# A change to a kernel

A Trainium2 kernel in raw Bass. Each change is traced through the code before it is run; then its result is given, and at the end why.

## The inputs

The reference program's inputs, by name, type and shape:

~~~text
L0_attn_x: float32 [2, 1024, 256]
L0_attn_norm_w: float32 [256]
L0_attn_norm_b: float32 [256]
L0_attn_x_proj_w: float32 [256, 256]
L0_attn_dt_proj_w: float32 [256, 128]
L0_attn_dt_proj_b: float32 [256]
L0_attn_A_log: float32 [256, 64]
L0_attn_D_param: float32 [256]
L0_attn_out_proj_w: float32 [256, 256]
L0_ffn_gate_w: float32 [64, 256]
L0_ffn_gate_bias: float32 [64]
L0_ffn_w_up_shared: float32 [256, 512]
L0_ffn_w_down_shared: float32 [512, 256]
L0_ffn_w1_experts: float32 [64, 256, 128]
L0_ffn_w2_experts: float32 [64, 128, 256]
~~~

## The kernel

This version passes the check below. Parts that the changes do not touch are left out, as marked.

~~~python
import numpy as np
import concourse.bass as bass
from concourse import mybir
from contextlib import ExitStack
P = 128
T = 2048
NBATCH = 2
L = T // NBATCH
D = 256
N = 64
RANK = 128
PERIOD = 64
EXPERTS, TOPK, GROUPS, TOPG = 64, 6, 8, 4
INTER, SHARED = 128, 512
SCALE = 2.5
EPS = 1e-5
BIG = 1e30
TT = T // P
BLK = 8
CH = D // BLK
PAIRS = CH // 2
SL = NBATCH * PAIRS
GRP = 8
PRE = 1
NPRE = PRE * SL
LATE = (BLK - 1) * SL + 7
COMB = 9
MBUF = 3
NPAIR = 80
SLOTS = SL // 2 * (BLK - 1 - PRE)
REST = 8
FIRST = 2
DEFER = 0
NMT = 2 * NPAIR
NXT = NMT
DLEAD, GLEAD, ULEAD = 2, 4, 3
SUB = 4
NPK = 4
NGS = 4
GSLEAD = 8
YPART = {1: (0, 6), 3: (6, 11), 5: (11, 16)}
assert LATE == (BLK - 1) * SL + GSLEAD - 1 and NMT >= (T * TOPK + EXPERTS * (P - 1)) // P
PARTS = 3
ROWS = PARTS * 2 * SUB
RING = 12
def state_space_and_experts(nc, x, xprojT, dtT, vecs, A_l, outT, gateT, gbias, w_up, w_down, w_exp, out):
    f32, bf16 = mybir.dt.float32, mybir.dt.bfloat16
    i32, u32 = mybir.dt.int32, mybir.dt.uint32
    ALU, ACT, AX = mybir.AluOpType, mybir.ActivationFunctionType, mybir.AxisListType
    ctx = ExitStack()
    with ctx:
        def sb(name, shape, dt=f32):
            return ctx.enter_context(nc.sbuf_tensor(name, shape, dt))
        def sem(name):
            return ctx.enter_context(nc.semaphore(name))
        pk_d = nc.dram_tensor("pk_d", (NBATCH * D // (2 * SUB), P, 512), bf16, kind="Internal").ap()
        xg_d = nc.dram_tensor("xg_d", (NXT * P, D), f32, kind="Internal").ap()
        xs_d = nc.dram_tensor("xs_d", (T, D), f32, kind="Internal").ap()
        yg_d = nc.dram_tensor("yg_d", (NMT * P, D), f32, kind="Internal").ap()
        g_d = nc.dram_tensor("g_d", (D, NBATCH, L), f32, kind="Internal").ap()
        ys_d = nc.dram_tensor("ys_d", (D, NBATCH, L), f32, kind="Internal").ap()
        map_d = nc.dram_tensor("map_d", (2 * P, 1), u32, kind="Internal").ap()
        X = sb("X", [P, TT, D])
        XN = sb("XN", [P, TT, D])
        xnT = sb("xnT", [P, 2, T])
        vec = sb("vec", [P, 2, 4])
        wn = sb("wn", [P, TT, TOPK])
# ... lines 68 to 73 left out
        CB = sb("CB", [P, NBATCH, PERIOD, 32])
        H = sb("H", [P, 2 * GRP, L])
        U = sb("U", [P, 4, L])
        GS = sb("GS", [P, 2, L])
        PK = sb("PK", [P, NPK, 512], bf16)
        sel = sb("sel", [P, SUB, P], bf16)
        YS = sb("YS", [P, 2, P])
        XG = sb("XG", [P, MBUF, 2, D])
        WE = sb("WE", [P, MBUF, 2, 2 * INTER + D])
        W1 = WE[:, :, :, 0:2 * INTER].rearrange("p a u (k i) -> p a u k i", k=2)
        W2 = WE[:, :, :, 2 * INTER:]
        XT = sb("XT", [P, 2, 2, P])
        RL = sb("RL", [P, 2, P])
        AS = sb("AS", [P, 2, P])
        YO = sb("YO", [P, MBUF, 2, D])
        ps = ctx.enter_context(nc.psum_tensor("ps", [P, 8, 512], f32))
        xn2T = H[:, 0:4, :].rearrange("p (h b) t -> p h (b t)", h=2)
        dpre = H[:, 4:6, :].rearrange("p b t -> p (b t)")
        Wproj = H[:, 6, 0:768].rearrange("p (k m) -> p k m", k=2)
        Wdt = H[:, 6, 768:1024]
        Wgate = U[:, 3, 0:128].rearrange("p (k m) -> p k m", k=2)
        XN2 = H[:, 8:12, :].rearrange("p a (b c) -> p (a b) c", c=D)
        flat = lambda a: a.rearrange("p a t -> p (a t)").bitcast(bf16).rearrange("p (a t) -> p a t", t=L)
        z_t = [U[:, 0, :], H[:, 7, :], U[:, 3, :], H[:, 7, :]]
        e_t = [U[:, 1, :], H[:, 14, :], U[:, 2, :], H[:, 14, :]]
        upper = lambda a: a.bitcast(bf16).rearrange("p (t two) -> p t two", two=2)[:, :, 1]
        u_t = [H[:, 13, :], H[:, 15, :]]
        l_t = [H[:, 8, :], H[:, 10, :]]
        prt3 = [flat(GS[:, :, :]), flat(H[:, 11:13, :])]
        prt = [flat(H[:, 9:10, :]), YO[:, 0:2, :, :].rearrange("p m u d -> p (m u d)").bitcast(bf16)
# ... lines 104 to 112 left out
        sc = U[:, 2, :]
# ... lines 114 to 116 left out
        OH = [H[:, 8 + k // 2, k % 2 * 512:(k % 2 + 1) * 512].bitcast(bf16) for k in range(TOPK)]
        pos = H[:, 11, :]
        tot = H[:, 12, :]
        rc = H[:, 13, :]
        small = H[:, 14, 0:832]
        weighted = [U[:, 1, :], U[:, 3, :], U[:, 2, :]]
        setup = XT[:, :, :, :].rearrange("p u k t -> p (u k t)")
        tri = setup[:, 0:64]
        iota_e = setup[:, 64:128]
# ... lines 126 to 136 left out
        w_in = sem("w_in")
# ... lines 138 to 152 left out
        job_done = sem("job_done")
# ... lines 154 to 156 left out
        act_evac = sem("act_evac")
        dve_evac = sem("dve_evac")
        proj_mm = sem("proj_mm")
        a_exp = sem("a_exp")
        z_ready = sem("z_ready")
        exp_ready = sem("exp_ready")
        ln_ready = sem("ln_ready")
        dt_done = sem("dt_done")
        g_done = sem("g_done")
        first_t = sem("first_part_of_dt")
        first_g = sem("first_part_of_g")
        rest_t = sem("rest_of_dt")
        rest_g = sem("rest_of_g")
        second_t = sem("second_part_of_dt")
        second_g = sem("second_part_of_g")
        split_t = sem("split_of_dt")
        split_g = sem("split_of_g")
        xn2_ready = sem("xn2_ready")
        oh_sc = sem("oh_sc")
        wn_summed = sem("wn_summed")
        pos_ready = sem("pos_ready")
        parts_stored = sem("parts_stored")
        oh_ready = sem("oh_ready")
# ... lines 180 to 183 left out
        slots_ready = sem("slots_ready")
        scattered = sem("scattered")
        chain = sem("chain")
# ... lines 187 to 226 left out
        def row(n):
            return WE[:, n % RING // 4, n % 4 // 2, n % 2 * D:(n % 2 + 1) * D]
        def at_least_0(value):
            return max(value, 0) if isinstance(value, int) else value
        def vector_tile(i):
            return i < NPRE or i >= LATE or i % 4 == 3
        def on_gpsimd(it, c):
            return not vector_tile(it * SL + c) if isinstance(it, int) else c % 4 != 3
        def by_gpsimd(it, c):
            if isinstance(it, int):
                return sum(not vector_tile(i) for i in range(it * SL + c))
            return (it - PRE) * (SL // 4 * 3) + c // 4 * 3 + min(c % 4, 3)
        def by_vector(it, c):
            if isinstance(it, int):
                return sum(vector_tile(i) for i in range(it * SL + c))
            return NPRE + (it - PRE) * (SL // 4) + c // 4
        def by_dma(it, c):
            if isinstance(it, int):
                return sum(not vector_tile(i) and i % 2 == 0 for i in range(it * SL + c))
            return (it - PRE) * (SL // 2) + (c + 1) // 2
        def by_act(it, c):
            if isinstance(it, int):
                return sum(not vector_tile(i) and i % 4 == 1 for i in range(it * SL + c))
            return (it - PRE) * (SL // 4) + (c + 2) // 4
        def dma_slot(c):
            return c // 2 % NGS
        def act_slot(c):
            return c // 4 % 2
        def g_rows_dma(it, c):
            return on_gpsimd(it, c) and c % 2 == 0
        def g_copy_act(it, c):
            return on_gpsimd(it, c) and c % 4 == 1
        def two_g(it, c):
            return isinstance(it, int) and (it * SL + c < NPRE or it * SL + c >= LATE)
        def half_g(it, c):
            return not two_g(it, c) and not on_gpsimd(it, c)
        def a_tile(c):
            return ps[:, 2 * (c % 2):2 * (c % 2) + 2, :].rearrange("p a c -> p (a c)")
        def copy_step(i, k):
            return {(NPRE + 1, 0): 28, (NPRE + 1, 1): 29, (NPRE + 5, 0): 30}.get((i, k), i - 8 + 2 * k)
        def copies(it, s):
            n = it * SL + s if isinstance(it, int) else 3 * SL + s
            return [(k, i - n + s) for i in range(n, n + 10) for k in range(2)
                    if NPRE <= i < LATE and i % 4 == 1 and copy_step(i, k) == n]
        def beyond(it, c):
            return isinstance(it, int) and it * SL + c >= BLK * SL
        PAIR_SLOT = [n for n in range(FIRST, SLOTS - 2) if (n - FIRST) % REST != REST - 1][:NPAIR]
        assert len(PAIR_SLOT) == NPAIR
        def pair_in(n):
            return PAIR_SLOT.index(n) if n in PAIR_SLOT else None
        def pairs_until(n):
            return sum(a <= n for a in PAIR_SLOT)
        block = ctx.enter_context(nc.Block())
        JOBS = ([(kind, 2 * g + h, who) for g in range(4) for kind, who in (("xn2T", "dve"), ("xnT", "act")) for h in range(2)]
                + [("dpre", q, "act") for q in range(3)] + [("dt", q, "dve") for q in range(2)]
                + [("dpre", 3, "act")] + [("dt", q, "dve") for q in range(2, 4)]
                + [("logit", q, "act") for q in range(2)] + [("B", q, "act") for q in range(4)]
                + [("C", q, "dve") for q in range(2)]
                + [("prefix", q, "act") for q in range(4)] + [("dt", q, "dve") for q in range(4, 8)])
        JN = {(k, q): n for n, (k, q, _) in enumerate(JOBS)}
        def bank_user(n):
            return n - 8 if n < 36 else n - 4
        def job_bank(n):
            return n % 8 if n < 36 else n - 36
        assert JN["prefix", 0] == 32 and JN["dt", 4] == 36 and [job_bank(JN["B", q]) for q in (2, 3)] == [4, 5]
        SH_FIRST, SH_LAST = 12, 24
        def shared_bank(step):
            return 4 + step % 2 if step < SH_LAST else 6
        def evac_no(n):
            return sum(1 for _, _, c in JOBS[:n + 1] if c == JOBS[n][2])
        @block.sync
        def _(sp):
            xv = x.rearrange("(k p) d -> p k d", p=P)
            for c in range(4):
                sp.dma_start(X[:, 4 * c:4 * c + 4, :], xv[:, 4 * c:4 * c + 4, :]).then_inc(s_x[c], 16)
            sp.dma_start(vec[:, :, :], vecs).then_inc(w_in, 16)
            sp.dma_start(Wgate, gateT).then_inc(w_in, 16)
            sp.dma_start(Wproj, xprojT).then_inc(w_in, 16)
            sp.dma_start(Wdt, dtT).then_inc(w_in, 16)
            sp.dma_start(Aneg[:, 0:P], A_l).then_inc(w_in, 16)
            sp.dma_start(wo[:, :, :], outT).then_inc(wend_in, 16)
            sp.dma_start(wup, w_up.rearrange("(k p) m -> p k m", p=P)).then_inc(wsh_in, 16)
# ... lines 309 to 313 left out
            def store_zeros(first, last):
                for c in range(first, last):
                    sp.dma_start(zr[:, 8 * c:8 * c + 8, :], zeros).then_inc(zeros_stored, 16)
# ... lines 317 to 322 left out
            def load_rates(block_no, b):
                sp.dma_start(Acur[:, b, :], Aneg[:, bass.ds(block_no * PAIRS, PAIRS)]).then_inc(s_acur[b], 16)
            def load_sub(block_no, q):
                sub = q // (PAIRS // SUB) * (D // (2 * SUB)) + q % (PAIRS // SUB)
                sp.dma_start(PK[:, q % NPK, :],
                             pk_d[bass.ds(block_no * (PAIRS // SUB) + sub, 1)].rearrange("s (c r) t -> (s r) c t", r=16))\
                    .then_inc(s_pk[q % NPK], 16)
            def load_g(block_no, c):
                b, pair = c // PAIRS % NBATCH, c % PAIRS
                for d2 in (1, 0):
                    sp.dma_start(gslot[dma_slot(c)][d2 * N:(d2 + 1) * N, :],
                                 g_d[bass.ds(block_no * CH + 2 * pair + d2, 1), b, :].broadcast_to((N, L)))\
                        .then_inc(s_gs[dma_slot(c)], 16)
# ... lines 336 to 372 left out
            def load_inputs(p):
                sp.dma_start(XG[:, p % MBUF, :, :],
                             xg_d[p * 2 * P:(p + 1) * 2 * P, :].rearrange("(u p) d -> p u d", p=P))\
                    .then_inc(s_mx[p % MBUF], 16)
            def experts_of(p):
                return [sp.value_load(emap[0:1, bass.ds(p * 2 + u, 1)], min_val=0, max_val=EXPERTS - 1)
                        for u in range(2)]
            def load_weights(es, p):
                for u in range(2):
                    sp.dma_start(WE[:, p % MBUF, u, :],
                                 w_exp[bass.ds(es[u], 1)].rearrange("e p n -> (e p) n")).then_inc(s_we[p % MBUF], 16)
            def store_group(F, blk, s):
                par = s // GRP % 2
                sp.wait_ge(y_evac, F + 1)
                b, half = (s // PAIRS), (s // GRP) % 2
                for d2 in range(2):
                    dst = ys_d.rearrange("(k w g q) b (r c) -> k w b q r g c", k=BLK, w=2, q=2, r=PERIOD)
                    dst = dst[bass.ds(blk, 1), half, b, d2].rearrange("k r g c -> (k r) g c")
                    src = YS[d2:P - 1 + d2:2, par, :].rearrange("r (g c) -> r g c", g=GRP)
                    sp.dma_start(dst, src).then_inc(s_ys[par], 16)
            def body(it, moe):
                for s in range(SL):
# ... lines 395 to 418 left out
                    if s % GRP == GRP - 1:
                        F = it * 4 + s // GRP - 1
# ... lines 421 to 468 left out
        def _(pool):
# ... lines 470 to 503 left out
            def scatter(n):
                k, t = n // TT, n % TT
                pool.indirect_dma_start(xg_d, bass.IndirectOffsetOnAxis(ap=slot[:, k, t:t + 1].bitcast(u32), axis=0),
                                        XN[:, t, :], None).then_inc(scattered, 16)
            def body(it):
                for s in range(SL):
                    c = s + GLEAD
                    if not beyond(it, c) and on_gpsimd(it, c):
                        rows = gslot[dma_slot(c)] if g_rows_dma(it, c) else GS[:, act_slot(c), :]
                        if g_rows_dma(it, c):
                            pool.wait_ge(s_gs[dma_slot(c)], (by_dma(it, c) - dma_slot(c)) * 32 // NGS + 32)
                        else:
                            pool.wait_ge(g_copied, 2 * by_act(it, c) + 2)
                        pool.wait_ge(scan_done, it * SL + c - 3)
                        b = c // PAIRS % NBATCH
                        nc.gpsimd.tensor_tensor(U[:, c % 4, :], rows, B2[:, b * L:(b + 1) * L],
                                                ALU.mult).then_inc(u_pool, 1)
                    i = it * SL + c - NPRE
                    if 0 <= i < 4 * (DEFER // 3) and i % 4 != 2:
                        scatter(TT * TOPK - DEFER + i // 4 * 3 + min(i % 4, 2))
            def weight(k):
                pool.wait_ge(oh_ready, TOPK)
                if k >= 2:
                    pool.wait_ge(wn_summed, k - 1)
                nc.gpsimd.tensor_tensor(weighted[k % 2], OH[k], sc, ALU.mult).then_inc(oh_sc, 1)
            for k in range(TOPK):
                weight(k)
            pool.wait_ge(slots_ready, 1)
            pool.wait_ge(zeros_stored, 16 * (NXT // 8 + 4))
            for n in range(TT * TOPK - DEFER):
                scatter(n)
# ... lines 535 to 539 left out
            for par in range(MBUF):
                pool.wait_ge(s_mo[par], 16 + 16 * len(range(par, NPAIR, MBUF)))
            for t in range(TT):
                for k in range(TOPK):
                    n = t * TOPK + k
                    pool.wait_ge(comb, at_least_0(n - RING + 1))
                    pool.indirect_dma_start(row(n), None, yg_d,
                                            bass.IndirectOffsetOnAxis(ap=slot[:, k, t:t + 1].bitcast(u32), axis=0))\
                        .then_inc(s_g[n % RING], 16)
        @block.scalar
        def _(act):
            act.wait_ge(stats_ready, 1)
            nc.scalar.activation(rstd[:, :, :], rtmp[:, :, :], ACT.Sqrt).then_inc(sqrt_ready, 1)
            for t in range(TT):
                act.wait_ge(xn_ready, t + 1)
                nc.scalar.activation(XN2[:, t, :], XN[:, t, :], ACT.Copy, scale=rstd[:, 1, t:t + 1]).then_inc(xn2_ready, 1)
            for q in range(8):
                act.wait_ge(job_done, JN["xnT", q] + 1)
                h, g4 = q % 2, q // 2
                nc.scalar.copy(xnT[:, h, 512 * g4:512 * g4 + 512], ps[:, job_bank(JN["xnT", q]), :])\
                    .then_inc(act_evac, 1)
            for q in range(4):
                n = JN["dpre", q]
                act.wait_ge(job_done, n + 1)
                nc.scalar.copy(dpre[:, 512 * q:512 * q + 512], ps[:, job_bank(n), :]).then_inc(act_evac, 1)
            def log_of_one_plus(q):
                act.wait_ge(exp_ready, q + 1)
                if q >= 2:
                    act.wait_ge(g_stored, 16 * 2)
                nc.scalar.activation(l_t[q % 2], e_t[q], ACT.Ln, bias=1.0).then_inc(ln_ready, 1)
            def exp_of(q):
                act.wait_ge(z_ready, q + 1)
                nc.scalar.activation(e_t[q], e_t[q], ACT.Exp).then_inc(exp_ready, 1)
            def first_part(q, kind):
                act.wait_ge(g_done if kind else dt_done, q + 1)
                if q >= 2:
                    act.wait_ge(parts_stored, 16 * 12)
                nc.scalar.copy(prt3[q % 2][:, 2 * kind, :], upper(l_t[q % 2] if kind else z_t[q]))\
                    .then_inc(first_g if kind else first_t, 1)
            def second_part(q, kind):
                act.wait_ge(rest_g if kind else rest_t, q + 1)
                nc.scalar.copy(prt3[q % 2][:, 2 * kind + 1, :], upper(u_t[q % 2] if kind else e_t[q]))\
                    .then_inc(second_g if kind else second_t, 1)
            exp_of(0)
            exp_of(1)
            log_of_one_plus(0)
            log_of_one_plus(1)
            first_part(0, 0)
            first_part(1, 0)
            first_part(0, 1)
            first_part(1, 1)
            for q in range(2):
                n = JN["logit", q]
                act.wait_ge(job_done, n + 1)
                nc.scalar.activation(U[:, 2, q * 512:(q + 1) * 512], ps[:, job_bank(n), :], ACT.Exp, scale=-1.0)\
                    .then_inc(act_evac, 1)
            second_part(0, 0)
            second_part(1, 0)
            second_part(0, 1)
            second_part(1, 1)
            act.wait_ge(w_in, 80)
            nc.scalar.activation(Aneg[:, 0:P], Aneg[:, 0:P], ACT.Exp).then_inc(a_exp, 1)
            for q in range(4):
                n = JN["B", q]
                act.wait_ge(job_done, n + 1)
                nc.scalar.copy(B2[:, 512 * q:512 * q + 512], ps[:, job_bank(n), :]).then_inc(act_evac, 1)
            act.wait_ge(wend_in, 16)
            for h in range(2):
                nc.scalar.activation(dwo[:, h, :], wo[:, h, :], ACT.Copy, scale=vec[:, h, 3:4]).then_inc(dwo_ready, 1)
            def shared_steps(first, last):
                for s in range(first, last):
                    q, i = s // 8, s % 8
                    bank = ps[:, shared_bank(s), :]
                    if i < 4:
                        n = 4 * q + i
                        act.wait_ge(up_mm, n + 1)
                        nc.scalar.activation(bank, bank, ACT.Relu).then_inc(up_relu, 1)
                        act.wait_ge(up_relu, n + 1)
                        nc.scalar.activation(hid[i], bank, ACT.Square).then_inc(up_sq, 1)
                    else:
                        t = 4 * q + i - 4
                        act.wait_ge(sh_mm, t + 1)
                        nc.scalar.copy(X[:, t, :], bank[:, 0:D]).then_inc(sh_copied, 1)
            shared_steps(0, SH_FIRST)
            for q in range(4):
                n = JN["prefix", q]
                act.wait_ge(job_done, n + 1)
                dst = pos if q < 2 else tot
                nc.scalar.copy(dst[:, 512 * (q % 2):512 * (q % 2) + 512], ps[:, job_bank(n), :]).then_inc(act_evac, 1)
            shared_steps(SH_FIRST, 20)
            exp_of(2)
            exp_of(3)
            shared_steps(20, 21)
            log_of_one_plus(2)
            log_of_one_plus(3)
            shared_steps(21, 22)
# ... lines 636 to 645 left out
            def decay(it, c):
                b, pair = c // PAIRS % NBATCH, c % PAIRS
                if pair == 0:
                    act.wait_ge(s_acur[b], (it + c // SL + 1) * 16)
                act.wait_ge(dt_bcast, it * SL + c + 1)
                nc.scalar.activation(a_tile(c), a_tile(c), ACT.Exp, scale=Acur[:, b, pair:pair + 1]).then_inc(a_ready, 1)
            def turn(h, b, first, last):
                yv = yT[:, h, b, :].rearrange("p (r c) -> p c r", r=PERIOD)[:, first:last, :]
                zv = xnT[:, h, b * L:(b + 1) * L].rearrange("p (c r) -> p c r", r=PERIOD)[:, first:last, :]
                nc.scalar.copy(zv, yv).then_inc(y_turned, 1)
            def evac_group(F, par):
                if isinstance(F, int) and F < 0:
                    return
                act.wait_ge(y_filled, F + 1)
                act.wait_ge(s_ys[par], at_least_0((F - par) * 16))
                nc.scalar.copy(YS[:, par, :], ps[:, 7, 0:P]).then_inc(y_evac, 1)
# ... lines 662 to 698 left out
            def outputs(p):
                act.wait_ge(moe_L2, p + 2)
                act.wait_ge(s_mo[p % MBUF], p // MBUF * 16 + 16)
                nc.scalar.copy(YO[:, p % MBUF, :, :].rearrange("p u d -> p (u d)"), ps[:, 6, :]).then_inc(moe_out, 1)
# ... lines 703 to 714 left out
        def _(dve):
            count = [0]
            def link(ins):
                count[0] += 1
                ins.then_inc(chain, 1)
                dve.wait_ge(chain, count[0])
            V = nc.vector
# ... lines 722 to 732 left out
            link(V.tensor_tensor(nwt[:, 0, :], nwt[:, 0, :], mv[:, :, 1], ALU.mult))
            V.tensor_scalar(rtmp[:, 1, :], nwt[:, 0, :], EPS, None, ALU.add).then_inc(stats_ready, 1)
            dve.wait_ge(sqrt_ready, 1)
            link(V.reciprocal(rstd[:, :, :], rstd[:, :, :]))
# ... lines 737 to 740 left out
            for k in range(TT):
                V.tensor_scalar(XN[:, k, :], X[:, k, :], mv[:, k, 0:1], rstd[:, 0, k:k + 1],
                                ALU.subtract, ALU.mult).then_inc(xn_ready, 1)
            dve.wait_ge(w_in, 80)
            for q in range(8):
                n = JN["xn2T", q]
                dve.wait_ge(job_done, n + 1)
                h, g4 = q % 2, q // 2
                V.tensor_scalar(xn2T[:, h, 512 * g4:512 * g4 + 512], ps[:, job_bank(n), :], vec[:, h, 0:1], vec[:, h, 1:2],
                                ALU.mult, ALU.add).then_inc(dve_evac, 1)
            def steps_of_two(h):
                two = (2 * h, 2 * h + 1)
                for q in two:
                    if q >= 2:
                        dve.wait_ge(first_t, q - 1)
                        dve.wait_ge(second_t, q - 1)
                    for c in range(2):
                        n = JN["dt", 2 * q + c]
                        dve.wait_ge(job_done, n + 1)
                        V.tensor_scalar(z_t[q][:, 512 * c:512 * c + 512], ps[:, job_bank(n), :], vec[:, h, 2:3], None, ALU.add)\
                            .then_inc(dve_evac, 1)
                    dve.wait_ge(dve_evac, evac_no(n))
                    V.scalar_tensor_tensor(e_t[q], z_t[q], -1.0, z_t[q], ALU.mult, ALU.min).then_inc(z_ready, 1)
                for q in two:
                    b = q % 2
                    dve.wait_ge(exp_ready, q + 1)
                    if q >= 2:
                        dve.wait_ge(second_g, q - 1)
                    link(V.tensor_scalar(u_t[b], e_t[q], 1.0, None, ALU.add))
                    link(V.scalar_tensor_tensor(u_t[b], u_t[b], -1.0, e_t[q], ALU.add, ALU.subtract))
                for q in two:
                    b = q % 2
                    dve.wait_ge(ln_ready, q + 1)
                    link(V.tensor_tensor(l_t[b], l_t[b], u_t[b], ALU.subtract))
                    V.scalar_tensor_tensor(z_t[q], z_t[q], 0.0, l_t[b], ALU.max, ALU.add).then_inc(dt_done, 1)
                    dve.wait_ge(dt_done, q + 1)
                for q in two:
                    b = q % 2
                    V.tensor_tensor(l_t[b], z_t[q], xn2T[:, h, b * L:(b + 1) * L], ALU.mult).then_inc(g_done, 1)
                for q in two:
                    V.tensor_tensor(e_t[q], z_t[q], upper(z_t[q]), ALU.subtract).then_inc(rest_t, 1)
                dve.wait_ge(g_done, 2 * h + 2)
                for q in two:
                    b = q % 2
                    V.tensor_tensor(u_t[b], l_t[b], upper(l_t[b]), ALU.subtract).then_inc(rest_g, 1)
                if h:
                    dve.wait_ge(parts_stored, 16 * 12)
                dve.wait_ge(rest_t, 2 * h + 2)
                for q in two:
                    V.tensor_tensor(prt[q % 2][:, 0, :], e_t[q], upper(e_t[q]), ALU.subtract).then_inc(split_t, 1)
                dve.wait_ge(rest_g, 2 * h + 2)
                for q in two:
                    b = q % 2
                    V.tensor_tensor(prt[b][:, 1, :], u_t[b], upper(u_t[b]), ALU.subtract).then_inc(split_g, 1)
            steps_of_two(0)
            dve.wait_ge(act_evac, evac_no(JN["logit", 1]))
            dve.wait_ge(bias_in, 16)
            dve.wait_ge(consts, 6)
            dve.wait_ge(split_g, 2)
            t8 = lambda a: a.rearrange("p (g e) -> p g e", e=8)
            t64 = lambda a: a.rearrange("p (t e) -> p t e", e=EXPERTS)
            g1, g2, g3, gs, pen = (small[:, 128 * n:128 * n + 128] for n in range(5))
            link(V.tensor_scalar(sc, sc, 1.0, None, ALU.add))
            link(V.reciprocal(sc, sc))
            dve.wait_ge(first_t, 2)
            dve.wait_ge(second_t, 2)
            link(V.tensor_tensor(t64(scb), t64(sc), bias_b.unsqueeze(1).broadcast_to((P, TT, EXPERTS)), ALU.add))
            dve.wait_ge(a_exp, 1)
            V.tensor_scalar(Aneg[:, 0:P], Aneg[:, 0:P], -1.0, None, ALU.mult).then_inc(aneg_ready, 1)
            V.memset(Aneg[:, P:], 0.0).then_inc(aneg_ready, 1)
            bc8 = lambda a: a.unsqueeze(2).broadcast_to((P, P, 8))
# ... lines 812 to 845 left out
            for k in range(TOPK):
                V.tensor_tensor(t64(OH[k]), iob, idf[:, :, k:k + 1].broadcast_to((P, TT, EXPERTS)),
                                ALU.is_equal).then_inc(oh_ready, 1)
            for k in range(TOPK):
                dve.wait_ge(oh_sc, k + 1)
                V.tensor_reduce(wn[:, :, k], t64(weighted[k % 2]), AX.X, ALU.add).then_inc(wn_summed, 1)
            dve.wait_ge(wn_summed, TOPK)
            wsum = small[:, 640:656]
            link(V.tensor_reduce(wsum, wn[:, :, :], AX.X, ALU.add))
# ... lines 855 to 857 left out
            link(V.tensor_tensor(wn[:, :, :], wn[:, :, :], wsum.unsqueeze(2).broadcast_to((P, TT, TOPK)), ALU.mult))
            dve.wait_ge(act_evac, evac_no(JN["prefix", 3]))
            run = t64(rb)
            link(V.tensor_copy(run[:, 0, :], t64(tot)[:, 0, :]))
# ... lines 862 to 883 left out
            def summed(k, src):
                return V.tensor_reduce(rc[:, 256 + 16 * k:272 + 16 * k], t64(src), AX.X, ALU.add)
# ... lines 886 to 891 left out
            for b in range(2):
# ... lines 893 to 896 left out
                V.tensor_copy(cv[0:N, :, 0:511:34], cp[0:N, :, :])
                V.tensor_copy(cv[N:P, :, 1:512:34], cp[N:P, :, :]).then_inc(dve_evac, 1)
            dve.wait_ge(slots_ready, 1)
            steps_of_two(1)
            dve.wait_ge(split_g, 4)
            def product(it, c, k):
                b = c // PAIRS % NBATCH
                if two_g(it, c):
                    dve.wait_ge(g_bcast, 2 * by_vector(it, c) + 2)
                    V.tensor_tensor(U[:, c % 4, :].rearrange("p (a c) -> p a c", a=2), ps[:, 4:6, :],
                                    B2[:, b * L:(b + 1) * L].rearrange("p (a c) -> p a c", a=2), ALU.mult)\
                        .then_inc(g_used, 2)
                else:
                    dve.wait_ge(g_bcast, 2 * by_vector(it, c) + k + 1)
                    V.tensor_tensor(U[:, c % 4, 512 * k:512 * k + 512], ps[:, 4, :],
                                    B2[:, b * L + 512 * k:b * L + 512 * k + 512], ALU.mult).then_inc(g_used, 1)
            def scan(it, s):
                i = it * SL + s
                if i == GRP - 1:
                    dve.wait_ge(first_t, 4)
                if isinstance(it, int) and i == GRP:
                    dve.wait_ge(parts_stored, 16 * 24)
                    dve.wait_ge(g_stored, 16 * 4)
                if s % GRP == 0:
                    dve.wait_ge(y_filled, at_least_0(it * 4 + s // GRP - 1))
                if on_gpsimd(it, s):
                    dve.wait_ge(u_pool, by_gpsimd(it, s) + 3)
                else:
                    dve.wait_ge(g_used, 2 * by_vector(it, s) + 2)
                dve.wait_ge(a_ready, i + 1)
                V.tensor_tensor_scan(H[:, (s // GRP % 2) * GRP + s % GRP, :],
                                     a_tile(s), U[:, s % 4, :], 0.0, ALU.mult, ALU.add).then_inc(scan_done, 1)
            def body(it, moe):
                for s in range(SL):
                    scan(it, s)
                    if not beyond(it, s + 1) and half_g(it, s + 1):
                        product(it, s + 1, 1)
                    if not beyond(it, s + ULEAD) and not on_gpsimd(it, s + ULEAD):
                        product(it, s + ULEAD, 0)
                    if isinstance(it, int) and it == BLK - 1 and s >= COMB:
                        for n in range(TT * TOPK * (s - COMB) // (SL - COMB), TT * TOPK * (s - COMB + 1) // (SL - COMB)):
                            combine(n)
            def combine(n):
                t, k = n // TOPK, n % TOPK
                dve.wait_ge(s_g[n % RING], 16 * (n // RING + 1))
                if n:
                    dve.wait_ge(comb, n)
                else:
                    dve.wait_ge(x_again, 16)
                V.scalar_tensor_tensor(XN[:, t, :], row(n), wn[:, t, k:k + 1], XN[:, t, :], ALU.mult, ALU.add)\
                    .then_inc(comb, 1)
# ... lines 948 to 963 left out
        def _(pe):
            mm = nc.tensor.matmul
            def shared_step(s):
                q, i = s // 8, s % 8
                o = ps[:, shared_bank(s), :]
                if s > SH_LAST:
                    if i <= 4:
                        pe.wait_ge(up_sq, 4 * q + i)
                    else:
                        pe.wait_ge(sh_copied, 4 * q + i - 4)
                elif i < 2:
                    pe.wait_ge(sh_copied, at_least_0(4 * q - 2 + i + 1))
                elif i < 6:
                    pe.wait_ge(up_sq, 4 * q + i - 1)
                else:
                    pe.wait_ge(sh_copied, 4 * q + i - 5)
                if i < 4:
                    for k in range(2):
                        ins = nc.tensor.matmul(o, wup[:, k, i * P:(i + 1) * P], xnT[:, k, 512 * q:512 * q + 512],
                                               start=(k == 0), stop=(k == 1))
                    ins.then_inc(up_mm, 1)
                else:
                    pe.wait_ge(up_sq, 4 * q + 4)
                    for k in range(4):
                        nc.tensor.matmul(o[:, 0:D], hid[k][:, (i - 4) * P:(i - 3) * P], wdn[:, k, :],
                                         start=(k == 0), stop=False)
                    t = 4 * q + i - 4
                    pe.wait_ge(dwo_ready, 2)
                    for h in range(2):
                        nc.tensor.matmul(o[:, 0:D], xnT[:, h, t * P:(t + 1) * P], dwo[:, h, :], start=False, stop=False)
                    ins = nc.tensor.matmul(o[:, 0:D], ident[:, :], X[:, t, :], start=False, stop=True)
                    ins.then_inc(sh_mm, 1)
            for n, (kind, q, _) in enumerate(JOBS):
                if (kind, q) == ("prefix", 0):
                    pe.wait_ge(wsh_in, 32)
                    pe.wait_ge(act_evac, evac_no(JN["B", 3]))
                    for s in range(SH_FIRST):
                        shared_step(s)
                bank = ps[:, job_bank(n), :]
                last = bank_user(n)
                if n >= 8 and JOBS[last][2] == "act":
                    pe.wait_ge(act_evac, evac_no(last))
                elif n >= 8:
                    pe.wait_ge(dve_evac, evac_no(last))
                if kind in ("xnT", "xn2T"):
                    if n == 0:
                        pe.wait_ge(consts, 1)
                    src = XN if kind == "xnT" else XN2
                    h, g4 = q % 2, q // 2
                    pe.wait_ge(xn_ready if kind == "xnT" else xn2_ready, 4 * g4 + 4)
                    for j in range(4):
                        ins = nc.tensor.transpose(bank[:, j * P:(j + 1) * P], src[:, 4 * g4 + j, h * P:(h + 1) * P],
                                                  ident[:, :])
                elif kind == "logit":
                    if q == 0:
                        pe.wait_ge(act_evac, 8)
                    for j in range(8):
                        t = 8 * q + j
                        for k in range(2):
                            ins = mm(bank[:, j * 64:(j + 1) * 64], xnT[:, k, t * P:(t + 1) * P], Wgate[:, k, :],
                                     start=(k == 0), stop=(k == 1))
                elif kind in ("B", "C", "dpre"):
                    if (kind, q) == ("dpre", 0):
                        pe.wait_ge(w_in, 80)
                    pe.wait_ge(dve_evac, 2 * q + 2 if kind == "dpre" else 8)
                    m0 = {"dpre": 0, "B": P, "C": 2 * P}[kind]
                    for k in range(2):
                        if kind == "C":
# ... lines 1032 to 1036 left out
                elif kind == "dt":
                    h, tq = q // 4, q % 4
                    pe.wait_ge(act_evac, evac_no(JN["dpre", tq]))
                    ins = mm(bank, Wdt[:, h * P:(h + 1) * P], dpre[:, 512 * tq:512 * tq + 512], start=True, stop=True)
                else:
                    if q == 0:
                        pe.wait_ge(oh_ready, TOPK)
                        pe.wait_ge(consts, 6)
                    for k in range(TOPK):
                        ins = mm(bank, ltri if q < 2 else onesb, OH[k][:, 512 * (q % 2):512 * (q % 2) + 512],
                                 start=(k == 0), stop=(k == TOPK - 1))
                ins.then_inc(job_done, 1)
            for s in range(SH_FIRST, SH_LAST):
                shared_step(s)
            pe.wait_ge(dve_evac, evac_no(JN["dt", 7]))
            pe.wait_ge(sh_copied, SH_LAST // 2)
            def y_rows(F, s, first, last):
                b = s // PAIRS
                hb = H[:, (s // GRP % 2) * GRP:(s // GRP % 2) * GRP + GRP, :]\
                    .rearrange("p g (c r) -> p g c r", r=PERIOD)
                if first == 0:
                    pe.wait_ge(scan_done, (F + 1) * GRP)
                    pe.wait_ge(y_evac, F)
                for i in range(first, last):
                    for j in range(4):
                        o = ps[32 * j:32 * j + 32, 7, 0:P].rearrange("p (g c) -> p g c", g=GRP)
                        ins = mm(o, CB[:, b, 16 * j + i, :], hb[:, :, :, 16 * j + i], start=(i == 0), stop=(i == 15))
                if last == 16:
                    ins.then_inc(y_filled, 1)
            def parts_for(it, c):
                q = c // SUB
                pe.wait_ge(s_pk[q % NPK], (it * (SL // SUB // NPK) + q // NPK + 1) * 16)
            def spread(g, c, bank):
                return mm(ps[:, bank, :], sel[32 * g:32 * g + ROWS, c % SUB, :],
                          PK[32 * g:32 * g + ROWS, c // SUB % NPK, :], start=True, stop=True)
            def bcast_dt(it, c):
                parts_for(it, c)
                pe.wait_ge(scan_done, at_least_0(it * SL + c - 1))
                spread(0, c, 2 * (c % 2))
                spread(1, c, 2 * (c % 2) + 1).then_inc(dt_bcast, 1)
# ... lines 1077 to 1089 left out
            def bcast_ga(it, c, k):
                a = by_act(it, c)
                parts_for(it, c)
                if isinstance(it, int) and it * SL + c == NPRE + 1:
                    pe.wait_ge(g_used, 2 * NPRE)
                if k or not isinstance(a, int) or a:
                    pe.wait_ge(g_copied, 2 * a + k)
                spread(2 + k, c, 5).then_inc(ga_bcast, 1)
            def body(it, moe):
                for s in range(SL):
# ... lines 1100 to 1133 left out
                    F = it * 4 + s // GRP - 1
# ... lines 1135 to 1143 left out
            def second_layer(p, copied):
                pe.wait_ge(moe_sq, p + 1)
                pe.wait_ge(moe_xT, copied)
                for u in range(2):
                    ins = mm(ps[:, 6, u * D:(u + 1) * D], AS[:, u, :], W2[:, p % MBUF, u, :], start=True, stop=True)
                ins.then_inc(moe_L2, 1)
# ... lines 1150 to 1160 left out
            def project(t, h):
                return mm(ps[:, t % 7, 0:D], xnT[:, h, t * P:(t + 1) * P], wo[:, h, :], start=(h == 0), stop=(h == 1))
# ... lines 1163 to 1180 left out
def kernel(**inputs):
# ... lines 1182 to 1186 left out
    def rows(m):
        return m.reshape(2, P, -1).transpose(1, 0, 2)
# ... lines 1189 to 1204 left out
    args = [nc.dram_tensor(k, v.shape, mybir.dt.from_np(v.dtype), kind="ExternalInput").ap() for k, v in arrays.items()]
    args.append(nc.dram_tensor("out_dram", (T, D), mybir.dt.float32, kind="ExternalOutput").ap())
# ... lines 1207 to 1210 left out
~~~

## The check

Each version is built for the chip and then run in the instruction-level simulator with its race detector on. The run must end, and the outputs must be finite and agree with the reference within bounds. A version can fail by a data race, a semaphore race, a deadlock, NaN or inf, wrong values, a read of memory that it has not written, or a refusal by the build. The simulator fills memory that was never written with NaN and refuses most reads of bytes that still belong to an earlier tile.

## Change 1, to the kernel above

~~~diff
--- before.py
+++ after.py
@@ -94,10 +94,10 @@
         Wgate = U[:, 3, 0:128].rearrange("p (k m) -> p k m", k=2)
         XN2 = H[:, 8:12, :].rearrange("p a (b c) -> p (a b) c", c=D)
         flat = lambda a: a.rearrange("p a t -> p (a t)").bitcast(bf16).rearrange("p (a t) -> p a t", t=L)
-        z_t = [U[:, 0, :], H[:, 7, :], U[:, 3, :], H[:, 7, :]]
-        e_t = [U[:, 1, :], H[:, 14, :], U[:, 2, :], H[:, 14, :]]
+        z_t = [U[:, 0, :], H[:, 7, :], H[:, 4, :], H[:, 5, :]]
+        e_t = [U[:, 1, :], H[:, 14, :], H[:, 6, :], H[:, 15, :]]
         upper = lambda a: a.bitcast(bf16).rearrange("p (t two) -> p t two", two=2)[:, :, 1]
-        u_t = [H[:, 13, :], H[:, 15, :]]
+        u_t = [H[:, 13, :], H[:, 15, :], H[:, 13, :], H[:, 14, :]]
         l_t = [H[:, 8, :], H[:, 10, :]]
         prt3 = [flat(GS[:, :, :]), flat(H[:, 11:13, :])]
         prt = [flat(H[:, 9:10, :]), YO[:, 0:2, :, :].rearrange("p m u d -> p (m u d)").bitcast(bf16)
@@ -119,7 +119,8 @@
         tot = H[:, 12, :]
         rc = H[:, 13, :]
         small = H[:, 14, 0:832]
-        weighted = [U[:, 1, :], U[:, 3, :], U[:, 2, :]]
+        weighted = [U[:, 1, :], U[:, 3, :]]
+        weighted_v = [GS[:, 0, :], GS[:, 1, :]]
         setup = XT[:, :, :, :].rearrange("p u k t -> p (u k t)")
         tri = setup[:, 0:64]
         iota_e = setup[:, 64:128]
@@ -158,6 +159,7 @@
         dve_evac = sem("dve_evac")
         proj_mm = sem("proj_mm")
         a_exp = sem("a_exp")
+        abs_ready = sem("abs_ready")
         z_ready = sem("z_ready")
         exp_ready = sem("exp_ready")
         ln_ready = sem("ln_ready")
@@ -277,12 +279,14 @@
         def pairs_until(n):
             return sum(a <= n for a in PAIR_SLOT)
         block = ctx.enter_context(nc.Block())
-        JOBS = ([(kind, 2 * g + h, who) for g in range(4) for kind, who in (("xn2T", "dve"), ("xnT", "act")) for h in range(2)]
+        JOBS = ([(kind, 2 * g + h, who) for g in range(2) for kind, who in (("xn2T", "dve"), ("xnT", "act")) for h in range(2)]
+                + [("xn2T", q, "dve") for q in range(4, 8)]
                 + [("dpre", q, "act") for q in range(3)] + [("dt", q, "dve") for q in range(2)]
                 + [("dpre", 3, "act")] + [("dt", q, "dve") for q in range(2, 4)]
+                + [("xnT", q, "act") for q in range(4, 8)]
                 + [("logit", q, "act") for q in range(2)] + [("B", q, "act") for q in range(4)]
                 + [("C", q, "dve") for q in range(2)]
-                + [("prefix", q, "act") for q in range(4)] + [("dt", q, "dve") for q in range(4, 8)])
+                + [("prefix", q, "act") for q in range(4)] + [("dt", q, "act") for q in range(4, 8)])
         JN = {(k, q): n for n, (k, q, _) in enumerate(JOBS)}
         def bank_user(n):
             return n - 8 if n < 36 else n - 4
@@ -524,9 +528,9 @@
             def weight(k):
                 pool.wait_ge(oh_ready, TOPK)
                 if k >= 2:
-                    pool.wait_ge(wn_summed, k - 1)
+                    pool.wait_ge(wn_summed, 2 * k - 2)
                 nc.gpsimd.tensor_tensor(weighted[k % 2], OH[k], sc, ALU.mult).then_inc(oh_sc, 1)
-            for k in range(TOPK):
+            for k in range(TOPK - 2):
                 weight(k)
             pool.wait_ge(slots_ready, 1)
             pool.wait_ge(zeros_stored, 16 * (NXT // 8 + 4))
@@ -553,23 +557,34 @@
             for t in range(TT):
                 act.wait_ge(xn_ready, t + 1)
                 nc.scalar.activation(XN2[:, t, :], XN[:, t, :], ACT.Copy, scale=rstd[:, 1, t:t + 1]).then_inc(xn2_ready, 1)
-            for q in range(8):
-                act.wait_ge(job_done, JN["xnT", q] + 1)
-                h, g4 = q % 2, q // 2
-                nc.scalar.copy(xnT[:, h, 512 * g4:512 * g4 + 512], ps[:, job_bank(JN["xnT", q]), :])\
-                    .then_inc(act_evac, 1)
+            def evacuate(kind, q, to):
+                n = JN[kind, q]
+                act.wait_ge(job_done, n + 1)
+                nc.scalar.copy(to, ps[:, job_bank(n), :]).then_inc(act_evac, 1)
+            def turned(q):
+                evacuate("xnT", q, xnT[:, q % 2, 512 * (q // 2):512 * (q // 2) + 512])
+            def absolute(q, c):
+                n = JN["dt", 2 * q + c]
+                act.wait_ge(job_done, n + 1)
+                return nc.scalar.activation(e_t[q][:, 512 * c:512 * c + 512], ps[:, job_bank(n), :], ACT.Abs,
+                                            bias=vec[:, q // 2, 2:3])
+            act.wait_ge(w_in, 80)
             for q in range(4):
-                n = JN["dpre", q]
-                act.wait_ge(job_done, n + 1)
-                nc.scalar.copy(dpre[:, 512 * q:512 * q + 512], ps[:, job_bank(n), :]).then_inc(act_evac, 1)
+                turned(q)
+            for q in range(3):
+                evacuate("dpre", q, dpre[:, 512 * q:512 * q + 512])
+            for c in range(2):
+                absolute(0, c).then_inc(abs_ready, 1)
+            evacuate("dpre", 3, dpre[:, 512 * 3:512 * 3 + 512])
             def log_of_one_plus(q):
                 act.wait_ge(exp_ready, q + 1)
                 if q >= 2:
                     act.wait_ge(g_stored, 16 * 2)
+                    act.wait_ge(slots_ready, 1)
                 nc.scalar.activation(l_t[q % 2], e_t[q], ACT.Ln, bias=1.0).then_inc(ln_ready, 1)
             def exp_of(q):
-                act.wait_ge(z_ready, q + 1)
-                nc.scalar.activation(e_t[q], e_t[q], ACT.Exp).then_inc(exp_ready, 1)
+                act.wait_ge(abs_ready, 2 * q + 2)
+                nc.scalar.activation(e_t[q], e_t[q], ACT.Exp, scale=-1.0).then_inc(exp_ready, 1)
             def first_part(q, kind):
                 act.wait_ge(g_done if kind else dt_done, q + 1)
                 if q >= 2:
@@ -578,12 +593,16 @@
                     .then_inc(first_g if kind else first_t, 1)
             def second_part(q, kind):
                 act.wait_ge(rest_g if kind else rest_t, q + 1)
-                nc.scalar.copy(prt3[q % 2][:, 2 * kind + 1, :], upper(u_t[q % 2] if kind else e_t[q]))\
+                nc.scalar.copy(prt3[q % 2][:, 2 * kind + 1, :], upper(u_t[q] if kind else e_t[q]))\
                     .then_inc(second_g if kind else second_t, 1)
             exp_of(0)
+            for c in range(2):
+                absolute(1, c).then_inc(abs_ready, 1)
             exp_of(1)
             log_of_one_plus(0)
             log_of_one_plus(1)
+            for q in range(4, 8):
+                turned(q)
             first_part(0, 0)
             first_part(1, 0)
             first_part(0, 1)
@@ -597,7 +616,6 @@
             second_part(1, 0)
             second_part(0, 1)
             second_part(1, 1)
-            act.wait_ge(w_in, 80)
             nc.scalar.activation(Aneg[:, 0:P], Aneg[:, 0:P], ACT.Exp).then_inc(a_exp, 1)
             for q in range(4):
                 n = JN["B", q]
@@ -626,10 +644,18 @@
                 act.wait_ge(job_done, n + 1)
                 dst = pos if q < 2 else tot
                 nc.scalar.copy(dst[:, 512 * (q % 2):512 * (q % 2) + 512], ps[:, job_bank(n), :]).then_inc(act_evac, 1)
-            shared_steps(SH_FIRST, 20)
-            exp_of(2)
-            exp_of(3)
-            shared_steps(20, 21)
+            act.wait_ge(job_done, JN["dt", 7] + 1)
+            act.wait_ge(split_g, 2)
+            for q in range(2, 4):
+                for c in range(2):
+                    n = JN["dt", 2 * q + c]
+                    nc.scalar.activation(z_t[q][:, 512 * c:512 * c + 512], ps[:, job_bank(n), :], ACT.Identity,
+                                         bias=vec[:, 1, 2:3]).then_inc(z_ready, 1)
+                    absolute(q, c).then_inc(act_evac, 1)
+            act.wait_ge(act_evac, evac_no(JN["dt", 7]))
+            for q in range(2, 4):
+                nc.scalar.activation(e_t[q], e_t[q], ACT.Exp, scale=-1.0).then_inc(exp_ready, 1)
+            shared_steps(SH_FIRST, 21)
             log_of_one_plus(2)
             log_of_one_plus(3)
             shared_steps(21, 22)
@@ -751,27 +777,27 @@
             def steps_of_two(h):
                 two = (2 * h, 2 * h + 1)
                 for q in two:
-                    if q >= 2:
-                        dve.wait_ge(first_t, q - 1)
-                        dve.wait_ge(second_t, q - 1)
-                    for c in range(2):
+                    for c in range(2 if h == 0 else 0):
                         n = JN["dt", 2 * q + c]
-                        dve.wait_ge(job_done, n + 1)
+                        dve.wait_ge(abs_ready, 2 * q + c + 1)
                         V.tensor_scalar(z_t[q][:, 512 * c:512 * c + 512], ps[:, job_bank(n), :], vec[:, h, 2:3], None, ALU.add)\
                             .then_inc(dve_evac, 1)
+                if h == 0:
                     dve.wait_ge(dve_evac, evac_no(n))
-                    V.scalar_tensor_tensor(e_t[q], z_t[q], -1.0, z_t[q], ALU.mult, ALU.min).then_inc(z_ready, 1)
+                else:
+                    dve.wait_ge(z_ready, 4)
                 for q in two:
                     b = q % 2
                     dve.wait_ge(exp_ready, q + 1)
                     if q >= 2:
+                        dve.wait_ge(second_t, 2)
                         dve.wait_ge(second_g, q - 1)
-                    link(V.tensor_scalar(u_t[b], e_t[q], 1.0, None, ALU.add))
-                    link(V.scalar_tensor_tensor(u_t[b], u_t[b], -1.0, e_t[q], ALU.add, ALU.subtract))
+                    link(V.tensor_scalar(u_t[q], e_t[q], 1.0, None, ALU.add))
+                    link(V.scalar_tensor_tensor(u_t[q], u_t[q], -1.0, e_t[q], ALU.add, ALU.subtract))
                 for q in two:
                     b = q % 2
                     dve.wait_ge(ln_ready, q + 1)
-                    link(V.tensor_tensor(l_t[b], l_t[b], u_t[b], ALU.subtract))
+                    link(V.tensor_tensor(l_t[b], l_t[b], u_t[q], ALU.subtract))
                     V.scalar_tensor_tensor(z_t[q], z_t[q], 0.0, l_t[b], ALU.max, ALU.add).then_inc(dt_done, 1)
                     dve.wait_ge(dt_done, q + 1)
                 for q in two:
@@ -782,7 +808,7 @@
                 dve.wait_ge(g_done, 2 * h + 2)
                 for q in two:
                     b = q % 2
-                    V.tensor_tensor(u_t[b], l_t[b], upper(l_t[b]), ALU.subtract).then_inc(rest_g, 1)
+                    V.tensor_tensor(u_t[q], l_t[b], upper(l_t[b]), ALU.subtract).then_inc(rest_g, 1)
                 if h:
                     dve.wait_ge(parts_stored, 16 * 12)
                 dve.wait_ge(rest_t, 2 * h + 2)
@@ -791,7 +817,7 @@
                 dve.wait_ge(rest_g, 2 * h + 2)
                 for q in two:
                     b = q % 2
-                    V.tensor_tensor(prt[b][:, 1, :], u_t[b], upper(u_t[b]), ALU.subtract).then_inc(split_g, 1)
+                    V.tensor_tensor(prt[b][:, 1, :], u_t[q], upper(u_t[q]), ALU.subtract).then_inc(split_g, 1)
             steps_of_two(0)
             dve.wait_ge(act_evac, evac_no(JN["logit", 1]))
             dve.wait_ge(bias_in, 16)
@@ -846,7 +872,13 @@
             for k in range(TOPK):
                 V.tensor_tensor(t64(OH[k]), iob, idf[:, :, k:k + 1].broadcast_to((P, TT, EXPERTS)),
                                 ALU.is_equal).then_inc(oh_ready, 1)
-            for k in range(TOPK):
+            dve.wait_ge(oh_ready, TOPK)
+            for j in range(2):
+                link(V.tensor_tensor(weighted_v[j], OH[TOPK - 2 + j], sc, ALU.mult))
+                V.tensor_reduce(wn[:, :, TOPK - 2 + j], t64(weighted_v[j]), AX.X, ALU.add).then_inc(wn_summed, 1)
+                dve.wait_ge(oh_sc, j + 1)
+                V.tensor_reduce(wn[:, :, j], t64(weighted[j]), AX.X, ALU.add).then_inc(wn_summed, 1)
+            for k in range(2, TOPK - 2):
                 dve.wait_ge(oh_sc, k + 1)
                 V.tensor_reduce(wn[:, :, k], t64(weighted[k % 2]), AX.X, ALU.add).then_inc(wn_summed, 1)
             dve.wait_ge(wn_summed, TOPK)
@@ -912,7 +944,7 @@
                                     B2[:, b * L + 512 * k:b * L + 512 * k + 512], ALU.mult).then_inc(g_used, 1)
             def scan(it, s):
                 i = it * SL + s
-                if i == GRP - 1:
+                if i == 5:
                     dve.wait_ge(first_t, 4)
                 if isinstance(it, int) and i == GRP:
                     dve.wait_ge(parts_stored, 16 * 24)
@@ -1016,7 +1048,7 @@
                                                   ident[:, :])
                 elif kind == "logit":
                     if q == 0:
-                        pe.wait_ge(act_evac, 8)
+                        pe.wait_ge(act_evac, evac_no(JN["xnT", 7]))
                     for j in range(8):
                         t = 8 * q + j
                         for k in range(2):
@@ -1025,7 +1057,7 @@
                 elif kind in ("B", "C", "dpre"):
                     if (kind, q) == ("dpre", 0):
                         pe.wait_ge(w_in, 80)
-                    pe.wait_ge(dve_evac, 2 * q + 2 if kind == "dpre" else 8)
+                    pe.wait_ge(dve_evac, evac_no(JN["xn2T", 2 * q + 1 if kind == "dpre" else 7]))
                     m0 = {"dpre": 0, "B": P, "C": 2 * P}[kind]
                     for k in range(2):
                         if kind == "C":
@@ -1048,7 +1080,7 @@
                 ins.then_inc(job_done, 1)
             for s in range(SH_FIRST, SH_LAST):
                 shared_step(s)
-            pe.wait_ge(dve_evac, evac_no(JN["dt", 7]))
+            pe.wait_ge(act_evac, evac_no(JN["dt", 7]))
             pe.wait_ge(sh_copied, SH_LAST // 2)
             def y_rows(F, s, first, last):
                 b = s // PAIRS
~~~

### Trace

1. The diff, in order.
 - Aliases: z_t[2], z_t[3] go to H[4], H[5]; e_t[2], e_t[3] to H[6], H[15]; u_t gains [2]=H[13], [3]=H[14].
 - weighted loses its third entry; weighted_v is GS[0], GS[1].
 - New semaphore abs_ready.
 - JOBS: xnT 4..7 move behind dt 3; dt 4..7 become "act".
 - Pool: weight(k) for k<4, waits wn_summed 2k-2.
 - Scalar: evacuate, turned, absolute (Abs with bias), exp with scale -1, dt 4..7 evacuated twice (Identity to z_t, Abs to e_t), a slots_ready wait.
 - Vector: steps_of_two rewritten, new weighted_v products, the scan's first_t wait at i==5.
 - Tensor: logit, dpre and final waits recomputed.

2. Job numbers. Two groups of 4+4 give 0..7: xn2T0,1=0,1; xnT0,1=2,3; xn2T2,3=4,5; xnT2,3=6,7. xn2T4..7=8..11; dpre0..2=12..14; dt0,1=15,16; dpre3=17; dt2,3=18,19; xnT4..7=20..23; logit=24,25; B=26..29; C=30,31; prefix=32..35; dt4..7=36..39. The assertion holds: prefix 0 is 32, dt 4 is 36, and B2, B3 are 28, 29 with banks 4, 5.

3. Is the act_evac order on ScalarE equal to the job order? ScalarE issues xnT0..3, dpre0..2, absolute(0), dpre3, then Exp and absolute(1), Ln, turned(4..7), logit, B, prefix, dt. Job order of "act" agrees, and absolute 0/1 increments abs_ready, not act_evac. Counts: xnT3=4, dpre2=7, dpre3=8, xnT7=12, logit=14, B=18, prefix=22, dt4..7=23..26. Each absolute(q,c) for q=2,3 increments act_evac once, giving 26.

4. dve_evac: xn2T0..7 gives 8, dt0..3 gives 12, C gives 14 (two per evac loop iteration at most is in lines partly shown; `V.tensor_copy(cv[N:P...` increments once per b). The dpre wait is evac_no of xn2T 2q+1 = 2q+2, as before. B and C wait 8.

5. Bank reuse for dt0..3. Both ScalarE (Abs) and VectorE (z add) read banks of jobs 15,16,18,19: 7,0,2,3. Do the two reads collide? VectorE waits `abs_ready, 2*q + c + 1`, which comes on completion of that bank's Abs. Sums: q=0 gives 1,2; q=1 gives 3,4. Released users: job 23 waits dve_evac for job 15, which implies Abs done. Closed for both readers. For q=1,c=0 the bank is 2, while ScalarE's next Abs is bank 3; distinct.

6. Cyclic waits in the first part? dt2,dt3 (18,19) need last users 10,11 (dve xn2T) and dpre tokens. dpre3 is job 17, bank 1, last user 9. dpre0 job 12 uses bank 4, last user xn2T2. ScalarE issues absolute(0) before dpre3; it needs dt1 (16), which precedes 17 on TensorE. dt0 needs dpre0; bank 7 last user xnT3. Exp(0) needs abs_ready 2. absolute(1) needs jobs 18,19. Ln(0) needs exp_ready. turned(4..7) needs 20..23: banks 4..7, last users dpre0..2 and dt0 via dve_evac 9. VectorE makes dve_evac 9 after abs 1. Progress holds. VectorE's u_t for q=0 waits exp_ready. Logit 24 uses bank 0, last user dt1, dve 10; 25 uses bank 1, dpre3, act 8. B0 job 26 bank 2, dt2; B1 bank 3, dt3. No cycle.

7. H[8..11] is XN2 with l_t: l_t[0]=H[8], l_t[1]=H[10]. Ln(0) writes H[8] when jobs through 19 are done (exp_of(1) waited on abs_ready 4); xn2T transposes 0..11 precede, so XN2 has been read. The xnT transposes read XN, which remains. Moving xnT late is harmless there: z_t[0], e_t[0] are in U, H[14], H[7]. xnT feeds logit, which waits act_evac 12, and later C/B.

8. Does Abs write e_t[0]=U[1] or e_t[1]=H[14] over something live? Old code wrote them at the same point from VectorE, after the same job_done. H[7] and U[0] likewise. Wgate is U[3], untouched until weighted. Bias vec is loaded within w_in; `act.wait_ge(w_in, 80)` precedes. Later Aneg's Exp relies on the same wait. Closed.

9. Math: e = exp(-|z|); the old code took min(-z,z) = -|z|. Same. u = (e+1)-1-e; log1p via l-u; unchanged.

10. Second half: z_t[2]=H[4], z_t[3]=H[5] are dpre's rows; e_t[2]=H[6] is Wproj/Wdt. Readers: dt 4..7 matmuls read dpre and Wdt; ScalarE waits `job_done, JN["dt", 7] + 1` = 40 before any write. B and C matmuls read Wproj; they are jobs 26..31, before 40. job_done increments on TensorE matmuls complete in program order, which the Trainium skill's TensorE page states. Closed. xn2T is H[0:4], not touched.

11. e_t[3]=H[15] is u_t[1]; its last readers from steps_of_two(0) are the split_g subtract and ScalarE's second_part(1,1). `act.wait_ge(split_g, 2)` covers VectorE; second_part ran earlier on ScalarE's strict FIFO, and prefix evacuations lie between. Is completion ordered? ScalarE's absolute writes H[15] long after, and act.wait_ge(job_done, 40) depends on act_evac values of later ScalarE instructions. Is H[15] used by routing between? OH occupies k//2+8, H[8..10]; pos=H[11], tot=H[12], rc=H[13], small=H[14]. The left-out alias lines 104 to 116 (scb, rb and others) hide whether H[4..6], H[15] hold anything; nothing printed does.

12. Reads of H[14] as u_t[3] versus `small`=H[14,0:832]: written by VectorE in steps_of_two(1), after slots_ready, on the same engine that uses small. H[13]=rc likewise. e_t[1]=H[14] was read by second_part(1,0), covered by `second_t, 2`. Old code wrote H[14] as e_t[3] later too. VectorE's u_t[3] write follows exp_ready and second_g>=2. Could Pool or DMA still read H[13]/H[14]? slots_ready marks the calculations ended; the slot tile is separate. u_t[0]=H[13] was already written at this point.

13. ScalarE's l_t[0]=H[8], l_t[1]=H[10] at log_of_one_plus(2) and log_of_one_plus(3) overwrite OH[0], OH[1], OH[4], OH[5]. Before, z_ready from steps_of_two(1) implied slots_ready; now exp is early, but the new `act.wait_ge(slots_ready, 1)` restores it. g_stored 32 stays. OH readers: prefix matmuls, weight products, rank use in VectorE; covered by slots_ready as the old order was. Does slots_ready come after Pool weights? wn_summed TOPK is awaited before it on VectorE. Good.

14. z_t/H[4], H[5] and e/H[6] are in the first scan group's buffer: scan s writes H[s], s=0..7. The scan at i==4 writes H[4]; i==5 writes H[5]. Readers of z_t[2]=H[4]: first_part(2,0) on ScalarE reads upper(z_t[2]), incrementing first_t to 3; z_t[3] gives 4. In the printed lines the scan waits for first_t only at `if i == 5: dve.wait_ge(first_t, 4)`. Is the scan at i=4 ordered behind first_part(2,0)? It was at GRP-1=7 for H[7]. First_part(2,0) waits `parts_stored, 16*12` and dt_done 3. steps_of_two(1) on VectorE itself waits parts_stored 192 and split_g 4, which do not include first_t. But the scan needs a_ready i+1=5, after ScalarE's decay(4), behind first_part(2,0) and (3,0) on the same ScalarE queue, a strict FIFO. Also the tile's dt broadcast needs PK from pk_d, built from parts that include prt3; scans of blocks with h=0 read the first half only.

15. Follow a_ready. ScalarE lines 636 to 645 are left out and hold the calls of first_part(2..3) and perhaps early decays. If first_part(2,0) stands before decay(4), then a_ready 5 completes after it in FIFO order. The guard is placed at i==5, instead of 4, with GRP-1=7 for H[7] in the old code. Under the old guard, z_t[2] was U[3], overwritten by the product of c=3 at s=0 (ULEAD 3), with no first_t wait printed before it. So the passing code ordered first_part(2,0) by another route by then: product(0,3) waits g_bcast, while scan(0,0) waits a_ready 1.

16. Then, is first_part(2,0) before decay(4)? The old U[3] write as product(0,3,0), for a two_g tile, occurs after scan(0,0) on VectorE, far earlier than scan 4. The passing code's race detector accepted it, so first_part(2,0) precedes an early a_ready or the PE's route. The hidden calls are unchanged by the diff, so H[4] at scan 4 is ordered at least as strongly. H[5] at scan 5 needs z_t[3], first_t 4: printed guard. H[6] at scan 6 overwrites e_t[2]: readers second_part(2,0) and the split subtract. Old e_t[2] was U[2], overwritten by product(0,2) before scan 0, so second_part(2,0) was ordered by then too. e_t[3]=H[15] and u_t[2], u_t[3] at H[13], H[14] are written by scans i=13..15, after parts_stored 16*24 at i==8.

17. Does parts_stored 384 cover second_part? It counts stores of parts, which read prt3 after the copies; old e_t[3]=H[14] and u_t[1]=H[15] relied on it. Closed.

18. Pool wait values: wn_summed order is k=4, 0, 5, 1, 2, 3. Weight 2 writes weighted[0] and waits 2k-2=2: sums of 4 and 0 done. Weight 3 waits 4: 5 and 1 done. VectorE's k=2 waits oh_sc 3. No cycle, and increments are in order on one engine. sc=U[2] is read by both engines with no writer. weighted_v uses GS, which is prt3[0]; its stores must be read out first. Is parts_stored for h=0 awaited before VectorE writes GS? The new lines wait only `oh_ready, TOPK`. GS holds first_t/first_g/second copies, read by store DMAs on the sync queue (store_parts is partly left out). steps_of_two(0) waits no parts_stored. In the printed lines VectorE waits parts_stored only at steps_of_two(1), `if h`, and scan i==8, both later.

19. Could another wait order those DMAs? oh_ready, scb, consts, bias_in and a_exp imply nothing of DMA completion; ScalarE's a_exp follows second_part(1,1), which only makes the store possible. Lines 812 to 845 are left out, and could hold a wait, but the diff adds none. prt3[0] is 8 KiB per partition, with the DMA reading it when issued; the Trainium skill's DMA page says only the full completion semaphore orders it. In the old code weighted was U[1], U[3], U[2]; U[1] is e_t[0], covered by second_t. The first GS writes there were first_part(2,0), with parts_stored 192. So this is a real unguarded write-after-read on what is printed.

20. Other places: the absolutes of q=2,3 and Identity are one engine on one bank, with no cross reader; `z_ready, 4` counts four Identity writes, and ScalarE's self wait on act_evac 26 covers e_t before Exp. The shared-expert banks 4, 5, 6 do not meet dt banks 0..3. TensorE's later wait on act_evac 26 covers banks 0..3. ScalarE issuing dt work before shared step 12 does not block it: jobs 36..39 precede shared step 12 on TensorE, and their banks 0..3 wait act_evac 19..22, the prefix evacuations already issued.

21. Weighing: semaphore counts, banks and deadlock close. The one access without a printed closing wait is `V.tensor_tensor(weighted_v[j], ...)` into GS while part stores of q=0 may still be reading prt3[0]. The forecast is a data race between that write and the store DMAs, tempered by the left-out VectorE lines.

Verdict before the run: it fails with a data race (chance of passing: 42 in 100).

### Result

The version passed the check. It also gave the right result on a Trainium2 chip.

## Why change 1 passed

A near version failed with a data race:

~~~text
RaceCondition: Single-core race (core 0)
READ(H) without proper synchronization with prior op WRITE(H) which is DVE instruction #147, but this READ is only synchronized with DVE instructions through #142.
Prior Instruction I-6863 : DVE TensorTensor out=[dt.bfloat16@H_set+20480:[[32768, 128], [1, 1024]]] in=[dt.float32@XT_set+64:[[512, 128], [0, 16], [1, 64]], dt.float32@H_set+14596:[[16384, 128], [8, 16], [0, 64]]] op=AluOpType.is_equal  update:S[oh_ready]++1
Current Instruction I-6865 : DVE TensorTensor out=[dt.float32@GS_set:[[2048, 128], [1, 1024]]] in=[dt.bfloat16@H_set+20480:[[32768, 128], [1, 1024]], dt.float32@U_set+2048:[[4096, 128], [1, 1024]]] op=AluOpType.mult  update:S[chain]++1
~~~

From that version to this one:

~~~diff
--- before.py
+++ after.py
@@ -581,4 +581,5 @@
                 if q >= 2:
                     act.wait_ge(g_stored, 16 * 2)
+                    act.wait_ge(slots_ready, 1)
                 nc.scalar.activation(l_t[q % 2], e_t[q], ACT.Ln, bias=1.0).then_inc(ln_ready, 1)
             def exp_of(q):
@@ -872,4 +873,5 @@
                 V.tensor_tensor(t64(OH[k]), iob, idf[:, :, k:k + 1].broadcast_to((P, TT, EXPERTS)),
                                 ALU.is_equal).then_inc(oh_ready, 1)
+            dve.wait_ge(oh_ready, TOPK)
             for j in range(2):
                 link(V.tensor_tensor(weighted_v[j], OH[TOPK - 2 + j], sc, ALU.mult))
~~~

The place the near run broke is the new VectorE product, `link(V.tensor_tensor(weighted_v[j], OH[TOPK - 2 + j], sc, ALU.mult))`. It reads one-hot masks that VectorE itself has just written. `dve.wait_ge(oh_ready, TOPK)` holds it until all six masks are complete.

The near version lacked that line. It also lacked the `slots_ready` wait before the late Ln, which this message does not concern. Its I-6863 writes bf16 H_set+20480, which is H[10], or `OH[4]`, with `oh_ready`++1. I-6865 reads it into GS (`weighted_v[0]`) with VectorE synchronized only through #142, while the write is #147. Deciding rule, from the message: the checker does not take VectorE program order as completion. The Vector engine page agrees that a same-engine read-after-write needs a semaphore, but says one intervening op removed the staleness it measured. The `OH[5]` write stands between here, so harm on chip is unclear; the near version on a chip is not run.

Before the change, Pool made every product behind its own `pool.wait_ge(oh_ready, TOPK)`.

The GS overwrite is likely ordered before the masks. `OH[2]` and `OH[3]` fill H[9], which is `prt[0]`, and ScalarE's `pos` and `tot` fill `prt3[1]` behind only `job_done`, whose prefix matmuls await `oh_ready`. The mask writes need the stores from `prt[0]` finished, and the `pos` and `tot` copies those from `prt3[1]`. The wait itself is not printed; if it is one `parts_stored` wait before the masks, it covers the stores from GS too, and the GS products follow the masks on VectorE.

The trace in hindsight. The end of step 18 and step 19 went wrong, and step 21 carried that into the verdict; step 18's counts hold. They took "The new lines wait only `oh_ready, TOPK`" to leave `weighted_v` racing with part stores from `prt3[0]`, and assumed that no earlier point had drained those stores.

The printed aliases pointed the other way. `prt[0]`, `flat(H[:, 9:10, :])`, is overwritten by `OH[2]` and `OH[3]`. `prt3[1]`, `flat(H[:, 11:13, :])`, is overwritten by `nc.scalar.copy(dst[:, ...` for `pos` and `tot`. The baseline passes with only `job_done` printed in front of that copy, and the prefix matmuls behind it wait on `oh_ready`. So the first part stores are very likely drained before the masks, by a wait in the lines left out, and the new products come later on the same VectorE queue. Step 16 used just this kind of inference from a passing overwrite for U[3]; step 18 did not. Step 7's aside that xnT feeds "later C/B" does not fit the printed wait either, which holds B and C for the xn2T evacuations; nothing rested on it.

Step 18 also quoted the deciding wait without testing its job: ordering the mask writes with VectorE's own reads. The passing version does not have the GS race named as the finding.

To carry over. When a product moves from Pool to the VectorE that writes its operands, check that it keeps a completion wait on those writes. For a buffer reused after DMA reads, check what older overwrites of sibling sources in the passing code already force to be finished.
